# A change to a kernel

A Trainium2 kernel in Tile for eight cores. Each change is traced through the code before it is run; then its result is given, and at the end why.

## The inputs

From the reference program:

~~~python
kernel_name = 'mk_decoder_preln_d1_seqx_r8_e6a80b'
~~~

The reference program's inputs, by name, type and shape, before any split over the cores:

~~~text
x: bfloat16 [8, 128, 256]
ctx_2048: bfloat16 [8, 128, 256]
L0_attn_wq_codes: bfloat16 [256, 2048]
L0_attn_wq_scales: bfloat16 [8, 2048]
L0_attn_bq: bfloat16 [2048]
L0_attn_wk_codes: bfloat16 [256, 2048]
L0_attn_wk_scales: bfloat16 [8, 2048]
L0_attn_bk: bfloat16 [2048]
L0_attn_wv_codes: bfloat16 [256, 2048]
L0_attn_wv_scales: bfloat16 [8, 2048]
L0_attn_bv: bfloat16 [2048]
L0_attn_wo_codes: bfloat16 [2048, 256]
L0_attn_wo_scales: bfloat16 [64, 256]
L0_attn_bo: bfloat16 [256]
L0_xattn_time_decay: bfloat16 [256]
L0_xattn_time_first: bfloat16 [256]
L0_ffn_W1: bfloat16 [7, 256, 256]
L0_ffn_Wg: bfloat16 [7, 256, 256]
L0_ffn_W2: bfloat16 [7, 256, 256]
L0_ffn_Ws1: bfloat16 [256, 256]
L0_ffn_Wsg: bfloat16 [256, 256]
L0_ffn_Ws2: bfloat16 [256, 256]
L0_ffn_gate_w: bfloat16 [256, 7]
L0_ffn_gate_b: bfloat16 [7]
L0_ffn_biases: bfloat16 [7]
~~~

## The kernel

This version passes the check below.

~~~python
import numpy as np
from concourse import mybir
from concourse.replica_groups import (
    PhysicalAddress,
    get_dma_mask_from_physical,
    logical_to_physical_core_id,
)
BF = mybir.dt.bfloat16
HF = mybir.dt.float16
F32 = mybir.dt.float32
ACT = mybir.ActivationFunctionType
OP = mybir.AluOpType
AX = mybir.AxisListType.X
CORES = ("core_a", "core_b", "hbm")
GROUPS = [list(range(8))]
P = 128
NE = 7
EPS = 1e-5
NEG = -1e38
def input_shard_spec():
    col, row, one = (None, CORES), (CORES, None), (CORES,)
    return {
        "x": (CORES, None, None),
        "ctx_2048": (CORES, None, None),
        "L0_attn_wq_codes": col, "L0_attn_wq_scales": col, "L0_attn_bq": one,
        "L0_attn_wk_codes": col, "L0_attn_wk_scales": col, "L0_attn_bk": one,
        "L0_attn_wv_codes": col, "L0_attn_wv_scales": col, "L0_attn_bv": one,
        "L0_attn_wo_codes": row, "L0_attn_wo_scales": row,
    }
def chip_core(arm, rank):
    return logical_to_physical_core_id(arm.logical - arm.logical % 8 + rank, arm.node_id_4)
def route(arm, rank):
    phys = chip_core(arm, rank)
    pa = PhysicalAddress.from_phys(phys, node_id=arm.node_id_4)
    return {"pid": pa.pnc, "routing_id": pa.rid,
            "dma_engine_mask": get_dma_mask_from_physical(int(arm) % 128, phys)}
def kernel(tc, ins, outs):
    nc = tc.nc
    out = outs[0]
    A = lambda n: ins["L0_attn_" + n]
    X = lambda n: ins["L0_xattn_" + n]
    F = lambda n: ins["L0_ffn_" + n]
    V, S, G, T = nc.vector, nc.scalar, nc.gpsimd, nc.tensor
    with tc.sbuf_pool(name="sb", bufs=1) as sb, tc.psum_pool(name="ps", bufs=1) as ps:
        def bank(tag, bufs, shape=(P, 512), dt=F32):
            return ps.tile(list(shape), dt, name=tag, tag=tag, bufs=bufs)
        def pj():
            return bank("b", 7)
        rscale = float(1.0 / np.sqrt(128.0))
        S.preload_act_table_set("natural_log_exp_and_others")
        cst = sb.tile([P, 512], HF, name="cst")
        V.memset(cst[:], 0.0)
        xs = sb.tile([P, 256], BF, name="xs")
        codes = sb.tile([P, 4, 2, 256], BF, name="codes")
        sc8 = sb.tile([P, 4, 256], BF, name="sc8")
        V.memset(sc8[:], 0.0)
        rows = sb.tile([2, P], BF, name="rows")
        urow = sb.tile([1, 256], BF, name="urow")
        bqr = sb.tile([2, P], BF, name="bqr")
        vrow = sb.tile([1, 512 + 2 * NE], BF, name="vrow")
        ctx = sb.tile([P, 256], BF, name="ctx")
        gw = sb.tile([P, 2, NE], BF, name="gw")
        ld = nc.sync.dma_start
        def load_w(i, n):
            ld(out=codes[:, i], in_=A(n + "_codes").rearrange("(c p) f -> p c f", p=P))
        ld(out=xs[:], in_=ins["x"][0])
        for i, n in enumerate(("wq", "wk", "wv", "wo")):
            load_w(i, n)
            ld(out=sc8[0:8, i], in_=A(n + "_scales")[:, :])
        ld(out=bqr[:], in_=A("bq").rearrange("(a b) -> a b", b=P))
        ld(out=vrow[:, 0:256], in_=A("bv")[None, :])
        ld(out=rows[:], in_=X("time_decay").rearrange("(a b) -> a b", b=P))
        ld(out=urow[:], in_=X("time_first")[None, :])
        ld(out=ctx[:], in_=ins["ctx_2048"][0])
        ld(out=vrow[:, 256:512], in_=A("bo")[None, :])
        ld(out=vrow[:, 512:512 + NE], in_=F("gate_b")[None, :])
        ld(out=vrow[:, 512 + NE:], in_=F("biases")[None, :])
        ld(out=gw[:], in_=F("gate_w").rearrange("(c p) e -> p c e", p=P))
        epst = sb.tile([P, 1], F32, name="epst")
        V.memset(epst[:], EPS)
        negones = sb.tile([P, P], HF, name="negones")
        V.memset(negones[:], -1.0)
        ones = sb.tile([P, P], HF, name="ones")
        V.memset(ones[:], 1.0)
        ident = sb.tile([P, P], HF, name="ident")
        G.affine_select(out=ident[:], in_=ones[:], pattern=[[-1, P]], compare_op=OP.is_equal,
                        fill=0.0, base=0, channel_multiplier=1)
        blk = sb.tile([P, 256], BF, name="blk")
        V.memset(blk[:], 1.0)
        G.affine_select(out=blk[:], in_=blk[:], pattern=[[1, 256]], compare_op=OP.is_ge,
                        fill=0.0, base=0, channel_multiplier=-32)
        G.affine_select(out=blk[:], in_=blk[:], pattern=[[-1, 256]], compare_op=OP.is_ge,
                        fill=0.0, base=31, channel_multiplier=32)
        def warm(n, lhsT=None, width=512):
            for _ in range(n):
                T.matmul(pj()[:, 0:width], cst[:, 0:P] if lhsT is None else lhsT,
                         cst[:, 0:width], start=True, stop=True)
        def layernorm(src, dst, name, pieces=1):
            st = sb.tile([P, 6], F32, name=name + "st")
            mv = sb.tile([P, 2], F32, name=name + "mv")
            rs = sb.tile([P, 2], F32, name=name + "rs")
            V.bn_stats(out=st[:], in_=src)
            V.bn_aggr(out=mv[:], in_=st[:])
            S.activation(out=rs[:, 0:1], in_=mv[:, 1:2], func=ACT.Ln, bias=epst[:])
            S.activation(out=rs[:, 1:2], in_=rs[:, 0:1], func=ACT.Exp, scale=-0.5)
            w_ = 256 // pieces
            for c in range(pieces):
                sl = slice(c * w_, c * w_ + w_)
                V.tensor_scalar(out=dst[:, sl], in0=src[:, sl], scalar1=mv[:, 0:1], scalar2=rs[:, 1:2],
                                op0=OP.subtract, op1=OP.mult)
        def transpose2(dst, src, eng):
            t = pj()
            for c in range(2):
                T.matmul(t[:, c * P:(c + 1) * P], src[:, c * P:(c + 1) * P], ident[:],
                         start=True, stop=True)
            if eng is S:
                S.activation(out=dst, in_=t[:, 0:256], func=ACT.Copy)
            elif eng is V:
                V.tensor_copy(out=dst, in_=t[:, 0:256])
            return t
        fin = sb.tile([P, 8, 256], BF, name="fin")
        G.memset(fin[:], 0.0)
        man = tc.manual_schedule(engines={mybir.EngineType.PE})
        man.__enter__()
        warm(3)
        xn = sb.tile([P, 256], HF, name="xn")
        layernorm(xs[:], xn[:], "ln0")
        warm(4)
        xnT = sb.tile([P, 256], HF, name="xnT")
        transpose2(xnT[:], xn, S)
        xall = sb.tile([P, 8, 256], HF, name="xall")
        with tc.collective(replica_groups=GROUPS, shared_outs=[xall[:]], sems=1) as cc:
            (recv,) = cc.sems
            inc = cc.remote_dma_broadcast_einops(
                xall[:], xnT[:], remote_sem=recv, repeat="R p f -> S p R f")
            cc.wait_inc(recv, inc, acquire=[xall[:]])
            ag = cc.last_trigger
        w = sb.tile([P, 4, 2, 256], HF, name="w")
        def dequant(i):
            t = pj()
            for c in range(2):
                T.matmul(t[:, c * 256:(c + 1) * 256], blk[:, c * P:(c + 1) * P], sc8[:, i], start=True, stop=True)
            V.tensor_tensor(out=w[:, i], in0=t[:].rearrange("p (a f) -> p a f", a=2),
                            in1=codes[:, i], op=OP.mult)
        dequant(0)
        dequant(1)
        dequant(2)
        warm(1)
        dequant(3)
        def after(load):
            tc.add_manual_dep(
                load.ins, ag.ins.name,
                mybir.DependencyInfo(mybir.DependencyClass.Sync, mybir.DependencyReason.DATA),
                reason="behind gather")
        W1 = sb.tile([P, 8, 2, 256], BF, name="W1")
        Wg = sb.tile([P, 8, 2, 256], BF, name="Wg")
        W2 = sb.tile([P, 8, 2, 256], BF, name="W2")
        for t, e, r in ((W1, "Ws1", "W1"), (Wg, "Wsg", "Wg"), (W2, "Ws2", "W2")):
            after(ld(out=t[:, 0], in_=F(e).rearrange("(c p) h -> p c h", p=P)))
            after(ld(out=t[:, 1:8].rearrange("p e c h -> p (e c) h"),
                     in_=F(r).rearrange("e (c p) h -> p (e c) h", p=P)))
        row_ps = pj()
        T.matmul(row_ps[:, 0:256], ones[0:1, :], vrow[:, 0:256], start=True, stop=True)
        bvb = sb.tile([P, 256], F32, name="bvb")
        S.activation(out=bvb[:], in_=row_ps[:, 0:256], func=ACT.Copy)
        warm(3)
        cols_ps = pj()
        T.matmul(cols_ps[:, 0:2], bqr[:], ident[0:2, 0:2], start=True, stop=True)
        cols = sb.tile([P, 6], F32, name="cols")
        S.activation(out=cols[:, 4:6], in_=cols_ps[:, 0:2], func=ACT.Copy, scale=rscale)
        q = sb.tile([P, 2, 8, P], HF, name="q")
        k = sb.tile([P, 2, 8, P], HF, name="k")
        v = sb.tile([P, 8, 256], HF, name="v")
        part = sb.tile([P, 8, 256], HF, name="part")
        def proj_qk(hf):
            sl = slice(4 * hf, 4 * hf + 4)
            for h in range(2):
                for i, dst in ((0, q), (1, k)):
                    t = pj()
                    for c in range(2):
                        T.matmul(t[:], w[:, i, c, h * P:(h + 1) * P], xall[:, sl, c * P:(c + 1) * P],
                                 start=(c == 0), stop=(c == 1))
                    o = dst[:, h, sl].rearrange("p b t -> p (b t)")
                    if i == 0 and hf == 1 and h == 1:
                        S.activation(out=o, in_=t[:], func=ACT.Identity, bias=cols[:, 5:6], scale=rscale)
                    elif i == 0:
                        V.tensor_scalar(out=o, in0=t[:], scalar1=rscale, scalar2=cols[:, 4 + h:5 + h],
                                        op0=OP.mult, op1=OP.add)
                    else:
                        S.activation(out=o, in_=t[:], func=ACT.Copy)
        def proj_v(bp):
            t = pj()
            for j in range(2):
                for c in range(2):
                    T.matmul(t[:, j * 256:(j + 1) * 256], xall[:, 2 * bp + j, c * P:(c + 1) * P], w[:, 2, c],
                             start=(c == 0), stop=(c == 1))
            V.tensor_tensor(out=v[:, 2 * bp:2 * bp + 2], in0=t[:].rearrange("p (a f) -> p a f", a=2),
                            in1=bvb[:, None, :].to_broadcast([P, 2, 256]), op=OP.add)
        ms, dg, pts, ots, rr = {}, {}, {}, {}, {}
        pairs = lambda g: [(n, 2 * g + n // 2, n % 2) for n in range(4)]
        def scores(g):
            s = pj()
            for n, b, h in pairs(g):
                T.matmul(s[:, n * P:(n + 1) * P], q[:, h, b], k[:, h, b], start=True, stop=True)
            m = sb.tile([P, 4], F32, name="m", bufs=2)
            V.tensor_reduce(out=m[:], in_=s[:].rearrange("p (n t) -> p n t", n=4), axis=AX, op=OP.max)
            dg[g] = diag = sb.tile([P, 4, P], HF, name="diag", bufs=2)
            G.tensor_tensor(out=diag[:], in0=ident[:, None, :].to_broadcast([P, 4, P]),
                            in1=m[:, :, None].to_broadcast([P, 4, P]), op=OP.mult)
        def probs(g):
            st = pj()
            for n, b, h in pairs(g):
                T.matmul(st[:, n * P:(n + 1) * P], k[:, h, b], q[:, h, b], start=(n == 0), stop=False)
            T.matmul(st[:], negones[:], dg[g][:].rearrange("p n t -> p (n t)"), start=False, stop=True)
            pts[g] = pt = sb.tile([P, 4, P], HF, name="pt", bufs=2)
            S.activation(out=pt[:].rearrange("p n t -> p (n t)"), in_=st[:], func=ACT.Exp)
        def attend(g):
            pt = pts[g]
            o = pj()
            dps = pj()
            for n, b, h in pairs(g):
                T.matmul(dps[:, n:n + 1], pt[:, n], ones[:, 0:1], start=True, stop=True)
            for n, b, h in pairs(g):
                T.matmul(o[:, n * P:(n + 1) * P], v[:, b, h * P:(h + 1) * P], pt[:, n],
                         start=True, stop=True)
            rr[g] = r = sb.tile([P, 4], F32, name="r", bufs=2)
            V.reciprocal(out=r[:], in_=dps[:, 0:4])
            ots[g] = ot = sb.tile([P, 4, P], HF, name="ot", bufs=2)
            of = ot[:].rearrange("p n t -> p (n t)")
            if g in (0, 2):
                V.tensor_copy(out=of, in_=o[:])
            elif g == 1:
                S.activation(out=of, in_=o[:], func=ACT.Copy)
            else:
                S.activation(out=of[:, 0:256], in_=o[:, 0:256], func=ACT.Copy)
                V.tensor_copy(out=of[:, 256:512], in_=o[:, 256:512])
        def project_out(g):
            ot, r = ots[g], rr[g]
            for j in range(2):
                pp = pj()
                for h in range(2):
                    T.matmul(pp[:, h * 256:(h + 1) * 256], ot[:, 2 * j + h], w[:, 3, h],
                             start=True, stop=True)
                t0 = sb.tile([P, 256], F32, name="t0", bufs=2)
                S.activation(out=t0[:], in_=pp[:, 0:256], func=ACT.Copy, scale=r[:, 2 * j:2 * j + 1])
                V.scalar_tensor_tensor(out=part[:, 2 * g + j], in0=pp[:, 256:512],
                                       scalar=r[:, 2 * j + 1:2 * j + 2],
                                       in1=t0[:], op0=OP.mult, op1=OP.add)
        proj_qk(0)
        proj_v(0)
        proj_v(1)
        scores(0)
        scores(1)
        c2_ps = pj()
        T.matmul(c2_ps[:, 0:2], rows[:], ident[0:2, 0:2], start=True, stop=True)
        S.activation(out=cols[:, 0:2], in_=c2_ps[:, 0:2], func=ACT.Copy)
        wdec = sb.tile([P, 2], F32, name="wdec")
        S.activation(out=wdec[:], in_=cols[:, 0:2], func=ACT.Exp)
        G.tensor_scalar(out=wdec[:], in0=wdec[:], scalar1=-1.0, scalar2=None, op0=OP.mult)
        ctxT = sb.tile([P, 2, P], HF, name="ctxT")
        transpose2(ctxT[:].rearrange("p c t -> p (c t)"), ctx, S)
        row2 = pj()
        T.matmul(row2[:, 0:NE], ones[0:1, :], vrow[:, 512 + NE:], start=True, stop=True)
        biasb = sb.tile([P, NE], F32, name="biasb")
        S.activation(out=biasb[:], in_=row2[:, 0:NE], func=ACT.Copy)
        proj_qk(1)
        proj_v(2)
        proj_v(3)
        scores(2)
        scores(3)
        probs(0)
        probs(1)
        attend(0)
        attend(1)
        probs(2)
        project_out(0)
        probs(3)
        attend(2)
        project_out(1)
        attend(3)
        project_out(2)
        project_out(3)
        parts = sb.tile([P, 8, 256], HF, name="parts")
        with tc.collective(replica_groups=GROUPS, shared_outs=[parts[:]], sems=1) as cc:
            (recv,) = cc.sems
            inc = cc.remote_dma_broadcast_einops(
                parts[:], part[:], remote_sem=recv, rearrange="R p S f -> S p R f")
            cc.wait_inc(recv, inc, acquire=[parts[:]])
        acc = bank("acc", 1)
        res = acc[:, 0:256]
        T.matmul(res, ident[:], xs[:], start=True, stop=False)
        T.matmul(res, ones[0:1, :], vrow[:, 256:512], start=False, stop=False)
        warm(10)
        for r in range(8):
            T.matmul(res, ident[:], parts[:, r], start=False, stop=(r == 7))
        kn = sb.tile([P, 256], HF, name="kn")
        layernorm(res, kn[:], "ln1", pieces=2)
        warm(6)
        kT = transpose2(None, kn, None)
        kT3 = kT[:, 0:256].rearrange("p (c t) -> p c t", c=2)
        pp = sb.tile([P, 2, P + 1], F32, name="pp")
        V.memset(pp[:, :, 0:1], NEG)
        for c in range(2):
            V.tensor_tensor_scan(out=pp[:, c, 1:], data0=wdec[:, c:c + 1].to_broadcast([P, P]), data1=kT3[:, c],
                                 initial=NEG, op0=OP.add, op1=OP.max)
        ku = pj()
        for c in range(2):
            T.matmul(ku[:, c * P:(c + 1) * P], kn[:, c * P:(c + 1) * P], ident[:], start=True, stop=False)
            T.matmul(ku[:, c * P:(c + 1) * P], urow[:, c * P:(c + 1) * P], ones[0:1, :], start=False, stop=True)
        ku3 = ku[:, 0:256].rearrange("p (c t) -> p c t", c=2)
        ea = sb.tile([P, 2, P], F32, name="ea")
        eb = sb.tile([P, 2, P], F32, name="eb")
        en = sb.tile([P, 2, P], HF, name="en")
        eo = sb.tile([P, 2, P], HF, name="eo")
        z = sb.tile([P, 2, P], F32, name="z")
        z1 = sb.tile([P, 2, P], F32, name="z1")
        z2 = sb.tile([P, 2, P], F32, name="z2")
        fo = sb.tile([P, 2, P], HF, name="fo")
        fn = sb.tile([P, 2, P], HF, name="fn")
        V.tensor_tensor(out=ea[:], in0=kT3, in1=pp[:, :, 1:], op=OP.subtract)
        S.activation(out=en[:], in_=ea[:], func=ACT.Exp)
        V.tensor_tensor(out=eb[:], in0=pp[:, :, 0:P], in1=pp[:, :, 1:], op=OP.subtract)
        for c in range(2):
            S.activation(out=eo[:, c], in_=eb[:, c], func=ACT.Exp, bias=wdec[:, c:c + 1])
        V.tensor_tensor(out=z[:], in0=pp[:, :, 0:P], in1=ku3, op=OP.subtract)
        V.tensor_scalar(out=z1[:], in0=z[:], scalar1=0.0, scalar2=None, op0=OP.min)
        S.activation(out=fo[:], in_=z1[:], func=ACT.Exp)
        S.activation(out=z2[:], in_=z[:], func=ACT.Relu)
        S.activation(out=fn[:], in_=z2[:], func=ACT.Exp, scale=-1.0)
        aa = sb.tile([P, 2, P + 1], HF, name="aa")
        bb = sb.tile([P, 2, P + 1], HF, name="bb")
        V.memset(aa[:, :, 0:1], 0.0)
        V.memset(bb[:, :, 0:1], 0.0)
        env = sb.tile([P, 2, P], HF, name="env")
        fnv = sb.tile([P, 2, P], HF, name="fnv")
        num = sb.tile([P, 2, P], HF, name="num")
        den = sb.tile([P, 2, P], HF, name="den")
        lden = sb.tile([P, 2, P], F32, name="lden")
        rden = sb.tile([P, 2, P], HF, name="rden")
        y = sb.tile([P, 2, P], HF, name="y")
        for c in range(2):
            V.tensor_tensor_scan(out=bb[:, c, 1:], data0=eo[:, c], data1=en[:, c],
                                 initial=0.0, op0=OP.mult, op1=OP.add)
        V.tensor_tensor(out=den[:], in0=bb[:, :, 0:P], in1=fo[:], op=OP.mult)
        V.tensor_tensor(out=env[:], in0=en[:], in1=ctxT[:], op=OP.mult)
        V.tensor_tensor_scan(out=aa[:, 0, 1:], data0=eo[:, 0], data1=env[:, 0],
                             initial=0.0, op0=OP.mult, op1=OP.add)
        V.tensor_tensor(out=den[:], in0=den[:], in1=fn[:], op=OP.add)
        S.activation(out=lden[:], in_=den[:], func=ACT.Ln)
        S.activation(out=rden[:], in_=lden[:], func=ACT.Exp, scale=-1.0)
        V.tensor_tensor_scan(out=aa[:, 1, 1:], data0=eo[:, 1], data1=env[:, 1],
                             initial=0.0, op0=OP.mult, op1=OP.add)
        G.tensor_tensor(out=fnv[:], in0=fn[:], in1=ctxT[:], op=OP.mult)
        V.tensor_tensor(out=num[:], in0=aa[:, :, 0:P], in1=fo[:], op=OP.mult)
        V.tensor_tensor(out=num[:], in0=num[:], in1=fnv[:], op=OP.add)
        V.tensor_tensor(out=y[:], in0=num[:], in1=rden[:], op=OP.mult)
        warm(5, lhsT=eo[:, 0])
        warm(4, lhsT=env[:, 0])
        for c in range(2):
            T.matmul(acc[:, c * P:(c + 1) * P], y[:, c], ident[:], start=False, stop=True,
                     skip_group_check=True)
        xf = sb.tile([P, 256], HF, name="xf")
        layernorm(res, xf[:], "ln2", pieces=2)
        warm(5, lhsT=y[:, 0])
        xfT = sb.tile([P, 2, P], HF, name="xfT")
        transpose2(xfT[:].rearrange("p c t -> p (c t)"), xf, V)
        lg = pj()
        for c in range(2):
            T.matmul(lg[:, 0:NE], xfT[:, c], gw[:, c], start=(c == 0), stop=False)
        T.matmul(lg[:, 0:NE], ones[0:1, :], vrow[:, 512:512 + NE], start=False, stop=True)
        mx = sb.tile([P, 1], F32, name="mx")
        V.tensor_reduce(out=mx[:], in_=lg[:, 0:NE], axis=AX, op=OP.max, negate=True)
        ge = sb.tile([P, NE], F32, name="ge")
        gs = sb.tile([P, 1], F32, name="gs")
        S.activation(out=ge[:], in_=lg[:, 0:NE], func=ACT.Exp, bias=mx[:], accum_out=gs[:])
        gr = sb.tile([P, 1], F32, name="gr")
        V.reciprocal(out=gr[:], in_=gs[:])
        bp8 = sb.tile([P, 8], F32, name="bp8")
        V.memset(bp8[:], NEG)
        V.scalar_tensor_tensor(out=bp8[:, 0:NE], in0=ge[:], scalar=gr[:], in1=biasb[:],
                               op0=OP.mult, op1=OP.add)
        top = sb.tile([P, 8], F32, name="top")
        V.max(out=top[:], in_=bp8[:])
        V.memset(top[:, 3:8], 3e38)
        left = sb.tile([P, 8], F32, name="left")
        V.match_replace(out=left[:], in_to_replace=top[:], in_values=bp8[:], imm_value=-3e38)
        sel = sb.tile([P, NE], F32, name="sel")
        gsel = sb.tile([P, 1], F32, name="gsel")
        V.scalar_tensor_tensor(out=sel[:], in0=left[:, 0:NE], scalar=-2e38, in1=ge[:],
                               op0=OP.is_lt, op1=OP.mult, accum_out=gsel[:])
        gr2 = sb.tile([P, 1], F32, name="gr2")
        V.reciprocal(out=gr2[:], in_=gsel[:])
        wt = sb.tile([P, NE], HF, name="wt")
        V.tensor_scalar(out=wt[:], in0=sel[:], scalar1=gr2[:], scalar2=None, op0=OP.mult)
        wB = sb.tile([P, NE, P], HF, name="wB")
        hws = {}
        def up(e):
            u = pj()
            for half, wt_ in ((0, W1), (1, Wg)):
                for hc in range(2):
                    reg = u[:, half * 256 + hc * P: half * 256 + (hc + 1) * P]
                    for c in range(2):
                        T.matmul(reg, wt_[:, e, c, hc * P:(hc + 1) * P], xfT[:, c],
                                 start=(c == 0), stop=(c == 1))
            sl = sb.tile([P, 2, P], HF, name="sl", bufs=4)
            S.activation(out=sl[:].rearrange("p c t -> p (c t)"), in_=u[:, 0:256], func=ACT.Silu)
            hh = sb.tile([P, 2, P], HF, name="hh", bufs=8)
            V.tensor_tensor(out=hh[:].rearrange("p c t -> p (c t)"), in0=u[:, 256:512],
                            in1=sl[:].rearrange("p c t -> p (c t)"), op=OP.mult)
            hws[e] = hh
        def weigh(e):
            hw = sb.tile([P, 2, P], HF, name="hw", bufs=8)
            (G if e in (3, 5) else V).tensor_tensor(
                out=hw[:], in0=hws[e][:], in1=wB[:, e - 1:e].to_broadcast([P, 2, P]), op=OP.mult)
            hws[e] = hw
        def down(e):
            for hc in range(2):
                T.matmul(res, hws[e][:, hc], W2[:, e, hc], start=False, stop=(e == 0 and hc == 1),
                         skip_group_check=True)
        for e in range(1, 6):
            up(e)
        wps = [pj(), pj()]
        for e in range(NE):
            T.matmul(wps[e // 4][:, (e % 4) * P:(e % 4 + 1) * P], wt[:, e:e + 1].to_broadcast([P, P]),
                     ident[:], start=True, stop=True)
        S.activation(out=wB[:, 0:4].rearrange("p e t -> p (e t)"), in_=wps[0][:], func=ACT.Copy)
        V.tensor_copy(out=wB[:, 4:7].rearrange("p e t -> p (e t)"), in_=wps[1][:, 0:3 * P])
        for e in range(1, 6):
            weigh(e)
        up(6)
        weigh(6)
        up(7)
        weigh(7)
        up(0)
        for e in (1, 2, 4, 3, 6, 5, 7, 0):
            down(e)
        mine = sb.tile([P, 256], BF, name="mine")
        V.tensor_copy(out=mine[:], in_=res)
        man.__exit__(None, None, None)
        with tc.collective(replica_groups=GROUPS, shared_outs=[fin[:]], sems=1) as cc:
            (recv,) = cc.sems
            for arm in tc.SwitchCoreId([mybir.EngineType.Pool]):
                r = arm.logical % 8
                if r:
                    cc.remote_dma(fin[:, r], mine[:], remote_sem=recv, **route(arm, 0))
                else:
                    inc = sum(get_dma_mask_from_physical(chip_core(arm, k), int(arm) % 128).bit_count()
                              for k in range(1, 8))
                    cc.wait_entry_barrier(synchronizes=[fin[:]])
                    cc.wait_inc(recv, inc, acquire=[fin[:, 1:8]])
        o3 = out.rearrange("r p f -> p r f")
        nc.sync.dma_start(out=o3[:, 0], in_=mine[:])
        nc.sync.dma_start(out=o3[:, 1:8], in_=fin[:, 1:8])
~~~

## The check

Each version is built for the chip and then run in the instruction-level simulator with its race detector on. The run must end, and the outputs must be finite and agree with the reference within bounds. A version can fail by a data race, a semaphore race, a deadlock, NaN or inf, wrong values, a read of memory that it has not written, or a refusal by the build. The simulator fills memory that was never written with NaN and refuses most reads of bytes that still belong to an earlier tile. Tile gives a tile its slot at its first write; tiles of one tag take their slots in the order in which the code first writes them, while other ready work may be reordered; a deadlock over slots is found when the kernel is built.

## Change 1, to the kernel above

~~~diff
--- before.py
+++ after.py
@@ -108,6 +108,7 @@
                 sl = slice(c * w_, c * w_ + w_)
                 V.tensor_scalar(out=dst[:, sl], in0=src[:, sl], scalar1=mv[:, 0:1], scalar2=rs[:, 1:2],
                                 op0=OP.subtract, op1=OP.mult)
+            return mv, rs
         def transpose2(dst, src, eng):
             t = pj()
             for c in range(2):
@@ -261,8 +262,12 @@
         transpose2(ctxT[:].rearrange("p c t -> p (c t)"), ctx, S)
         row2 = pj()
         T.matmul(row2[:, 0:NE], ones[0:1, :], vrow[:, 512 + NE:], start=True, stop=True)
-        biasb = sb.tile([P, NE], F32, name="biasb")
-        S.activation(out=biasb[:], in_=row2[:, 0:NE], func=ACT.Copy)
+        T.matmul(row2[:, 8:8 + NE], ones[0:1, :], vrow[:, 512:512 + NE], start=True, stop=True)
+        for c in range(2):
+            T.matmul(row2[:, 16:16 + NE], ones[:], gw[:, c], start=(c == 0), stop=(c == 1))
+        rowb = sb.tile([P, 24], F32, name="rowb")
+        S.activation(out=rowb[:, 0:23], in_=row2[:, 0:23], func=ACT.Copy)
+        biasb, gbb, csb = rowb[:, 0:NE], rowb[:, 8:8 + NE], rowb[:, 16:16 + NE]
         proj_qk(1)
         proj_v(2)
         proj_v(3)
@@ -293,91 +298,121 @@
         warm(10)
         for r in range(8):
             T.matmul(res, ident[:], parts[:, r], start=False, stop=(r == 7))
+        man.__exit__(None, None, None)
+        man = tc.manual_schedule(engines={
+            mybir.EngineType.PE, mybir.EngineType.DVE, mybir.EngineType.Activation})
+        man.__enter__()
+        def pair(name, dt, w_=P):
+            return sb.tile([P, 2, w_], dt, name=name)
         kn = sb.tile([P, 256], HF, name="kn")
-        layernorm(res, kn[:], "ln1", pieces=2)
+        mv1, rs1 = layernorm(res, kn[:], "ln1", pieces=2)
+        std1 = sb.tile([P, 1], F32, name="std1")
+        S.activation(out=std1[:], in_=rs1[:, 0:1], func=ACT.Exp, scale=0.5)
         warm(6)
         kT = transpose2(None, kn, None)
         kT3 = kT[:, 0:256].rearrange("p (c t) -> p c t", c=2)
-        pp = sb.tile([P, 2, P + 1], F32, name="pp")
-        V.memset(pp[:, :, 0:1], NEG)
-        for c in range(2):
-            V.tensor_tensor_scan(out=pp[:, c, 1:], data0=wdec[:, c:c + 1].to_broadcast([P, P]), data1=kT3[:, c],
-                                 initial=NEG, op0=OP.add, op1=OP.max)
         ku = pj()
         for c in range(2):
             T.matmul(ku[:, c * P:(c + 1) * P], kn[:, c * P:(c + 1) * P], ident[:], start=True, stop=False)
             T.matmul(ku[:, c * P:(c + 1) * P], urow[:, c * P:(c + 1) * P], ones[0:1, :], start=False, stop=True)
         ku3 = ku[:, 0:256].rearrange("p (c t) -> p c t", c=2)
-        ea = sb.tile([P, 2, P], F32, name="ea")
-        eb = sb.tile([P, 2, P], F32, name="eb")
-        en = sb.tile([P, 2, P], HF, name="en")
-        eo = sb.tile([P, 2, P], HF, name="eo")
-        z = sb.tile([P, 2, P], F32, name="z")
-        z1 = sb.tile([P, 2, P], F32, name="z1")
-        z2 = sb.tile([P, 2, P], F32, name="z2")
-        fo = sb.tile([P, 2, P], HF, name="fo")
-        fn = sb.tile([P, 2, P], HF, name="fn")
+        kT2 = transpose2(None, kn, None)
+        pp = pair("pp", F32, P + 1)
+        aa, bb = pair("aa", HF, P + 1), pair("bb", HF, P + 1)
+        G.memset(pp[:, :, 0:1], NEG)
+        G.memset(aa[:, :, 0:1], 0.0)
+        G.memset(bb[:, :, 0:1], 0.0)
+        for c in range(2):
+            V.tensor_tensor_scan(out=pp[:, c, 1:], data0=wdec[:, c:c + 1].to_broadcast([P, P]), data1=kT3[:, c],
+                                 initial=NEG, op0=OP.add, op1=OP.max)
+        ea, eb, z, z1, z2, lden = (pair(n, F32) for n in ("ea", "eb", "z", "z1", "z2", "lden"))
+        en, eo, fo, fn, env, fnv, num, den, rden, y, knT = (
+            pair(n, HF) for n in ("en", "eo", "fo", "fn", "env", "fnv", "num", "den", "rden", "y", "knT"))
+        G.tensor_tensor(out=eb[:], in0=pp[:, :, 0:P], in1=pp[:, :, 1:], op=OP.subtract)
         V.tensor_tensor(out=ea[:], in0=kT3, in1=pp[:, :, 1:], op=OP.subtract)
         S.activation(out=en[:], in_=ea[:], func=ACT.Exp)
-        V.tensor_tensor(out=eb[:], in0=pp[:, :, 0:P], in1=pp[:, :, 1:], op=OP.subtract)
+        V.tensor_tensor(out=z[:], in0=pp[:, :, 0:P], in1=ku3, op=OP.subtract)
         for c in range(2):
             S.activation(out=eo[:, c], in_=eb[:, c], func=ACT.Exp, bias=wdec[:, c:c + 1])
-        V.tensor_tensor(out=z[:], in0=pp[:, :, 0:P], in1=ku3, op=OP.subtract)
         V.tensor_scalar(out=z1[:], in0=z[:], scalar1=0.0, scalar2=None, op0=OP.min)
+        V.tensor_scalar(out=z2[:], in0=z[:], scalar1=0.0, scalar2=None, op0=OP.max)
         S.activation(out=fo[:], in_=z1[:], func=ACT.Exp)
-        S.activation(out=z2[:], in_=z[:], func=ACT.Relu)
         S.activation(out=fn[:], in_=z2[:], func=ACT.Exp, scale=-1.0)
-        aa = sb.tile([P, 2, P + 1], HF, name="aa")
-        bb = sb.tile([P, 2, P + 1], HF, name="bb")
-        V.memset(aa[:, :, 0:1], 0.0)
-        V.memset(bb[:, :, 0:1], 0.0)
-        env = sb.tile([P, 2, P], HF, name="env")
-        fnv = sb.tile([P, 2, P], HF, name="fnv")
-        num = sb.tile([P, 2, P], HF, name="num")
-        den = sb.tile([P, 2, P], HF, name="den")
-        lden = sb.tile([P, 2, P], F32, name="lden")
-        rden = sb.tile([P, 2, P], HF, name="rden")
-        y = sb.tile([P, 2, P], HF, name="y")
-        for c in range(2):
-            V.tensor_tensor_scan(out=bb[:, c, 1:], data0=eo[:, c], data1=en[:, c],
+        S.activation(out=knT[:].rearrange("p c t -> p (c t)"), in_=kT2[:, 0:256], func=ACT.Copy)
+        G.tensor_tensor(out=fnv[:], in0=fn[:], in1=ctxT[:], op=OP.mult)
+        def scan(dst, src, c):
+            V.tensor_tensor_scan(out=dst[:, c, 1:], data0=eo[:, c], data1=src[:, c],
                                  initial=0.0, op0=OP.mult, op1=OP.add)
+        scan(bb, en, 0)
+        scan(bb, en, 1)
+        V.tensor_tensor(out=env[:], in0=en[:], in1=ctxT[:], op=OP.mult)
         V.tensor_tensor(out=den[:], in0=bb[:, :, 0:P], in1=fo[:], op=OP.mult)
-        V.tensor_tensor(out=env[:], in0=en[:], in1=ctxT[:], op=OP.mult)
-        V.tensor_tensor_scan(out=aa[:, 0, 1:], data0=eo[:, 0], data1=env[:, 0],
-                             initial=0.0, op0=OP.mult, op1=OP.add)
+        scan(aa, env, 0)
         V.tensor_tensor(out=den[:], in0=den[:], in1=fn[:], op=OP.add)
         S.activation(out=lden[:], in_=den[:], func=ACT.Ln)
         S.activation(out=rden[:], in_=lden[:], func=ACT.Exp, scale=-1.0)
-        V.tensor_tensor_scan(out=aa[:, 1, 1:], data0=eo[:, 1], data1=env[:, 1],
-                             initial=0.0, op0=OP.mult, op1=OP.add)
-        G.tensor_tensor(out=fnv[:], in0=fn[:], in1=ctxT[:], op=OP.mult)
+        scan(aa, env, 1)
+        mcs = sb.tile([P, NE], F32, name="mcs")
+        V.tensor_scalar(out=mcs[:], in0=csb, scalar1=mv1[:, 0:1], scalar2=None, op0=OP.mult)
         V.tensor_tensor(out=num[:], in0=aa[:, :, 0:P], in1=fo[:], op=OP.mult)
+        warm(5, lhsT=eo[:, 0])
+        lgk = pj()
+        for c in range(2):
+            T.matmul(lgk[:, 0:NE], knT[:, c], gw[:, c], start=(c == 0), stop=(c == 1))
+        gx1 = sb.tile([P, NE], F32, name="gx1")
+        V.scalar_tensor_tensor(out=gx1[:], in0=lgk[:, 0:NE], scalar=std1[:], in1=mcs[:],
+                               op0=OP.mult, op1=OP.add)
         V.tensor_tensor(out=num[:], in0=num[:], in1=fnv[:], op=OP.add)
         V.tensor_tensor(out=y[:], in0=num[:], in1=rden[:], op=OP.mult)
-        warm(5, lhsT=eo[:, 0])
         warm(4, lhsT=env[:, 0])
         for c in range(2):
             T.matmul(acc[:, c * P:(c + 1) * P], y[:, c], ident[:], start=False, stop=True,
                      skip_group_check=True)
+        lgy = pj()
+        for c in range(2):
+            T.matmul(lgy[:, 0:NE], y[:, c], gw[:, c], start=(c == 0), stop=(c == 1))
         xf = sb.tile([P, 256], HF, name="xf")
-        layernorm(res, xf[:], "ln2", pieces=2)
+        st2 = sb.tile([P, 6], F32, name="ln2st")
+        mv2 = sb.tile([P, 2], F32, name="ln2mv")
+        rs2 = sb.tile([P, 2], F32, name="ln2rs")
+        gx2 = sb.tile([P, NE], F32, name="gx2")
+        ngc = sb.tile([P, NE], F32, name="ngc")
+        ngl = sb.tile([P, NE], F32, name="ngl")
+        mn = sb.tile([P, 1], F32, name="mn")
+        xfT = pair("xfT", HF)
+        V.bn_stats(out=st2[:], in_=res)
+        V.tensor_tensor(out=gx2[:], in0=lgy[:, 0:NE], in1=gx1[:], op=OP.add)
+        V.bn_aggr(out=mv2[:], in_=st2[:])
+        S.activation(out=rs2[:, 0:1], in_=mv2[:, 1:2], func=ACT.Ln, bias=epst[:])
+        S.activation(out=rs2[:, 1:2], in_=rs2[:, 0:1], func=ACT.Exp, scale=-0.5)
+        V.scalar_tensor_tensor(out=ngc[:], in0=csb, scalar=mv2[:, 0:1], in1=gx2[:],
+                               op0=OP.mult, op1=OP.subtract)
+        def norm(c):
+            sl = slice(c * P, c * P + P)
+            V.tensor_scalar(out=xf[:, sl], in0=res[:, sl], scalar1=mv2[:, 0:1], scalar2=rs2[:, 1:2],
+                            op0=OP.subtract, op1=OP.mult)
+        norm(0)
+        V.scalar_tensor_tensor(out=ngl[:], in0=ngc[:], scalar=rs2[:, 1:2], in1=gbb,
+                               op0=OP.mult, op1=OP.subtract)
+        norm(1)
         warm(5, lhsT=y[:, 0])
-        xfT = sb.tile([P, 2, P], HF, name="xfT")
-        transpose2(xfT[:].rearrange("p c t -> p (c t)"), xf, V)
-        lg = pj()
-        for c in range(2):
-            T.matmul(lg[:, 0:NE], xfT[:, c], gw[:, c], start=(c == 0), stop=False)
-        T.matmul(lg[:, 0:NE], ones[0:1, :], vrow[:, 512:512 + NE], start=False, stop=True)
-        mx = sb.tile([P, 1], F32, name="mx")
-        V.tensor_reduce(out=mx[:], in_=lg[:, 0:NE], axis=AX, op=OP.max, negate=True)
+        xt = [pj(), pj()]
+        for c in range(2):
+            T.matmul(xt[c][:, 0:P], xf[:, c * P:(c + 1) * P], ident[:], start=True, stop=True)
+        V.tensor_copy(out=xfT[:, 0], in_=xt[0][:, 0:P])
+        V.tensor_reduce(out=mn[:], in_=ngl[:], axis=AX, op=OP.min)
         ge = sb.tile([P, NE], F32, name="ge")
         gs = sb.tile([P, 1], F32, name="gs")
-        S.activation(out=ge[:], in_=lg[:, 0:NE], func=ACT.Exp, bias=mx[:], accum_out=gs[:])
+        S.activation(out=ge[:], in_=ngl[:], func=ACT.Exp, bias=mn[:], scale=-1.0, accum_out=gs[:])
+        V.tensor_copy(out=xfT[:, 1], in_=xt[1][:, 0:P])
+        man.__exit__(None, None, None)
+        man = tc.manual_schedule(engines={mybir.EngineType.PE})
+        man.__enter__()
         gr = sb.tile([P, 1], F32, name="gr")
         V.reciprocal(out=gr[:], in_=gs[:])
         bp8 = sb.tile([P, 8], F32, name="bp8")
-        V.memset(bp8[:], NEG)
-        V.scalar_tensor_tensor(out=bp8[:, 0:NE], in0=ge[:], scalar=gr[:], in1=biasb[:],
+        G.memset(bp8[:], NEG)
+        V.scalar_tensor_tensor(out=bp8[:, 0:NE], in0=ge[:], scalar=gr[:], in1=biasb,
                                op0=OP.mult, op1=OP.add)
         top = sb.tile([P, 8], F32, name="top")
         V.max(out=top[:], in_=bp8[:])
@@ -417,20 +452,19 @@
             for hc in range(2):
                 T.matmul(res, hws[e][:, hc], W2[:, e, hc], start=False, stop=(e == 0 and hc == 1),
                          skip_group_check=True)
-        for e in range(1, 6):
+        for e in range(1, 4):
             up(e)
         wps = [pj(), pj()]
         for e in range(NE):
             T.matmul(wps[e // 4][:, (e % 4) * P:(e % 4 + 1) * P], wt[:, e:e + 1].to_broadcast([P, P]),
                      ident[:], start=True, stop=True)
         S.activation(out=wB[:, 0:4].rearrange("p e t -> p (e t)"), in_=wps[0][:], func=ACT.Copy)
-        V.tensor_copy(out=wB[:, 4:7].rearrange("p e t -> p (e t)"), in_=wps[1][:, 0:3 * P])
-        for e in range(1, 6):
+        S.activation(out=wB[:, 4:7].rearrange("p e t -> p (e t)"), in_=wps[1][:, 0:3 * P], func=ACT.Copy)
+        for e in range(1, 4):
             weigh(e)
-        up(6)
-        weigh(6)
-        up(7)
-        weigh(7)
+        for e in range(4, 8):
+            up(e)
+            weigh(e)
         up(0)
         for e in (1, 2, 4, 3, 6, 5, 7, 0):
             down(e)
~~~

### Trace

1. Hunks in diff order.
 - `layernorm` returns `mv, rs`.
 - `row2` (PSUM, tag `b`) gains `row2[:, 8:15]` and `row2[:, 16:23]`. `biasb` becomes a slice of the new `rowb` [P, 24] F32, filled by one copy of columns 0:23.
 - The PE-only manual schedule closes and one for PE, DVE and Activation opens. `std1`, `knT`, `mcs`, `gx1`, `gx2`, `ngc`, `ngl` and `mn` are new, and so are the PSUM tiles `kT2`, `lgk`, `lgy` and `xt[0..1]`.
 - `eb`, `fnv` and the memsets move to GpSimd. `z2` moves to DVE.
 - The logits are rebuilt from sums, without `lg`. The manual schedule returns to PE only.
 - The tail interleaves `up`/`weigh` differently and moves one `wB` copy to ScalarE.

2. Returned names. `mv1` is `ln1mv` and `rs1` is `ln1rs`. `rs1[:, 0:1]` holds Ln(var+eps), written by ScalarE before `std1` reads it. Exp with scale 0.5 gives sqrt(var+eps). All of these columns have writers.

3. `row2` by columns, with NE = 7. The first matmul writes `row2[:, 0:NE]`, columns 0..6. The second writes `row2[:, 8:8 + NE]`, columns 8..14. The loop writes `row2[:, 16:16 + NE]`, columns 16..22, with c=0 starting and c=1 adding. Columns 7 and 15 appear in no output. The copy is `S.activation(out=rowb[:, 0:23], in_=row2[:, 0:23], func=ACT.Copy)`, which reads columns 0..22. Is there any other write of columns 7 and 15 under this tile? Between `row2 = pj()` and the copy there are only those four matmuls. `start=True` clears has_written bits and not data, as the Trainium skill's PSUM page states, so it gives columns 7 and 15 no value. The old copy read exactly 0:NE, all written.

4. What lies in columns 7 and 15? Tiles of tag `b` by first write: `warm(3)` is 1-3, `warm(4)` 4-7, the xn transpose 8, dequant 0-2 are 9-11, warm 12, dequant(3) 13, `row_ps` 14, `warm(3)` 15-17, `cols_ps` 18. Then `proj_qk(0)` is 19-22, `proj_v` 23-24, scores 25-26, `c2_ps` 27, the ctx transpose 28, `row2` 29. With seven slots taken in rotation, 29 falls where 22 was. Tile 22 is the h=1 k projection, written by `T.matmul(t[:], ...)` over all 512 columns. Columns 7 and 15 then hold that earlier tile's bytes.
 Does the result depend on the rotation? The first seven tiles are full-width warms (`cst[:, 0:width]`, width 512), so every slot had columns 7 and 15 written by an older tile. Whichever slot is taken, the read meets bytes of another tile, 2 fp32 columns on 128 partitions. The check refuses this on reading, although nothing uses `rowb[:, 7]` or `rowb[:, 15]` afterwards.

5. Does later use matter? `biasb` is 0:7, `gbb` 8:15 and `csb` 16:23, so the junk never reaches an output. That closes wrong values from these columns, but not the read itself.

6. Accumulation flags in `row2`. The second and third `start=True` clear the bank's bits, but earlier groups are finished and only bits are cleared. The c=1 matmul follows c=0 directly on PE, so it adds. Data in 0..6 and 8..14 survives.

7. Could the build find a slot cycle first? After `warm(6)` the tiles are `kT`, `ku`, `kT2`. Call their slots 0, 1, 2, and take the seven in rotation. `warm(5, lhsT=eo[:, 0])` takes 3, 4, 5, 6, 0. Slot 0 needs `kT`'s readers, the pp scans and `ea`, which precede `eo` and need no later PE work. `lgk` takes 1 and waits for `z`, issued on DVE early. In rotation `warm(4)` takes 2..5 and waits for `knT`, which ScalarE issues before `lden`. `lgy` takes 6. The next warm takes 0..4, where slot 1 needs `gx1`. DVE issues `gx1` before `y`, and it depends on `lgk`, `std1` and `mcs`. `xt` takes 5 and 6, and slot 6 needs `gx2`, which is on DVE ahead of `norm(0)`. No edge runs backwards.

8. Manual order across engines. DVE runs the pp scans, `ea`, `z`. ScalarE runs `std1`, `en`, `eo`. `eo` needs `eb` on GpSimd, which needs only `pp`. DVE `z1`, `z2` feed `fo`, `fn`. `gx1` sits before the final `num` add and waits for PE's `lgk`; PE before it waits for `eo` and `knT` only. DVE's `den` add precedes ScalarE's `lden`, which precedes `rden` and `y`. There is no cycle.

9. Tail slots. `up(1..3)` take three, `wps` two; readers of the `up` tiles do not need `wB`. `sl` has 4 slots, `hh` and `hw` 8 each. `weigh(e)` for 4..7 follows its `up`. These orders terminate. `up(0)` writes `hws[0]`, which `down(0)` reads unweighted, as before.

10. Operands. GpSimd's `eb` and `fnv` touch only SBUF. The memsets target `pp`, `aa`, `bb` and `bp8` in SBUF. Each DVE op has at most one PSUM tensor input: `z` has `ku3`, `gx1` has `lgk`, `gx2` has `lgy`. Matmul outputs fit one bank, and banks are 7 + 1 = 8.

11. Arithmetic. res = std1·kn + mean1, so res·gw = std1·lgk + mean1·csb = `gx1`. Adding `lgy` gives `gx2` for the updated row. `ngc` = mean2·csb − gx2 and `ngl` = rs2·ngc − gb, the negated logits. Exp(−ngl + min ngl) is the old softmax numerator, up to fp16 rounding. The acc bank receives `y` before `bn_stats(in_=res)` reads it, a dependency Tile tracks. No gross value fault appears; rounding near a top-3 tie remains a small possibility.

12. Weighing. Steps 3 and 4 give a fault on every schedule: columns 7 and 15 of `row2` are read but have no writer in this tile, and older tiles left bytes there. It is met in the attention phase, ahead of the rebuilt logits. The slot, order and arithmetic checks leave nothing that the build would refuse earlier. The forecast is a refused read of unwritten or foreign PSUM bytes.

Verdict before the run: it reads memory that it has not written, or goes out of bounds (chance of passing: 5 in 100).

### Result

The version read memory that it had not written, or went out of bounds.

~~~text
concourse.bass_interp.WorkerFailure: Worker process crashed during simulation: 1 (exit code 1), 2 (exit code 1), 3 (exit code 1), 4 (exit code 1), 5 (exit code 1), 6 (exit code 1), 7 (exit code 1), 8 (exit code 1)
Worker 1 raised RuntimeError: Attempt to read data for psum tensor b_284 (id: 29) accessed memory that's potentially conflicting with
- b_239 (line 46, id: 22)
(The other workers' errors are in this exception's `raised`, and on stderr.)
~~~

## Trying a fix

Steps 3 and 4 found this: `b_284` (id 29) is `row2`, and `b_239` (id 22) is the h=1 k projection whose bytes still fill columns 7 and 15. The 0:23 copy needs a writer for every column; packing three seven-column groups at 0, 7 and 14 supplies that.

~~~diff
--- before.py
+++ after.py
@@ -263,10 +263,10 @@
         row2 = pj()
         T.matmul(row2[:, 0:NE], ones[0:1, :], vrow[:, 512 + NE:], start=True, stop=True)
-        T.matmul(row2[:, 8:8 + NE], ones[0:1, :], vrow[:, 512:512 + NE], start=True, stop=True)
-        for c in range(2):
-            T.matmul(row2[:, 16:16 + NE], ones[:], gw[:, c], start=(c == 0), stop=(c == 1))
-        rowb = sb.tile([P, 24], F32, name="rowb")
-        S.activation(out=rowb[:, 0:23], in_=row2[:, 0:23], func=ACT.Copy)
-        biasb, gbb, csb = rowb[:, 0:NE], rowb[:, 8:8 + NE], rowb[:, 16:16 + NE]
+        T.matmul(row2[:, NE:2 * NE], ones[0:1, :], vrow[:, 512:512 + NE], start=True, stop=True)
+        for c in range(2):
+            T.matmul(row2[:, 2 * NE:3 * NE], ones[:], gw[:, c], start=(c == 0), stop=(c == 1))
+        rowb = sb.tile([P, 3 * NE], F32, name="rowb")
+        S.activation(out=rowb[:], in_=row2[:, 0:3 * NE], func=ACT.Copy)
+        biasb, gbb, csb = rowb[:, 0:NE], rowb[:, NE:2 * NE], rowb[:, 2 * NE:3 * NE]
         proj_qk(1)
         proj_v(2)
~~~

The writes cover columns 0..6, 7..13 and 14..20, exactly the 21 columns copied, so no foreign byte is read. Each start is a multiple of four bytes, as fp32 needs, and the slot count is unchanged. The first fault stopped the run before the rebuilt logits, so a hidden order fault or a rounding change near a top-3 tie remains possible; neither shows in the code, so a pass is likely. Chance of passing: 88 in 100.

The patched version passed the check.

The run confirms that the packed layout passes the whole check, so no second fault that this check finds was hidden behind the read; the patched version was not run on a chip. The patch cures the fault: the copy of 21 columns reads only what the three groups write, and no order is added. It gives up only the eight-column spacing. The copy was the other place to mend, as three copies of `NE` columns.

## Why change 1 failed

The deciding rule is the check's refusal of bytes that still belong to an earlier tile. The Trainium skill's PSUM page adds that `start=True` clears bits over the bank and not data. Before the change, the copy of `row2[:, 0:NE]` read only written columns. By the code, a chip would suffer no harm, since no slice uses the two stray columns of `rowb`.

The trace in hindsight. The forecast was right, by the real cause. Steps 3 and 4 decided it, and both hold.

Step 8 is false in "waits for `eo` and `knT` only": `lgk` also takes the slot of `ku`, whose reader is `z`, as step 7 itself says, and the warm before it reuses the slot of `kT`, read by the `pp` scans and `ea`. The order still has no cycle.

Step 1 is false in saying that `fnv` moves to GpSimd: the kernel before the change already computes it with `G.tensor_tensor`, and the diff only issues it earlier. This does not touch the verdict.

The patched version, which changes only the `row2` and `rowb` lines, settles the doubts about slot cycles, operand legality and rounding near a top-3 tie for the check.

To carry over. When several small matmul results are packed into one PSUM tile and evacuated by one copy, list the written columns and compare them with the copy's range, since padding between groups is read even if no later slice uses it.
